# A change to a kernel

A Trainium2 kernel in raw Bass. Each change is traced through the code before it is run; then its result is given, and at the end why.

## The inputs

From the reference program:

~~~python
kernel_name = 'mk_macaron_d1_jaxref_r8_69a2a2'
_drawn_inputs = setup_inputs
def setup_inputs(seed: int=0):
    np.random.seed(seed)
    _w = jnp.asarray
    def _L0_attn_setup():
        import jax, jax.numpy as jnp
        import numpy as np
        COSINE_SIM_SCALE = 8.0
        LN_EPS = 1e-05
        HEADS = 8
        def _l2norm(t, eps=1e-12):
            return t * jax.lax.rsqrt(jnp.sum(t * t, axis=-1, keepdims=True) + eps)
        key = jax.random.key(seed)
        k1, k2, k3 = jax.random.split(key, 3)
        b, n, dim = (2, 256, 128)
        inner = 64
        return {'x': jax.random.normal(k1, (b, n, dim), dtype=jnp.float32), 'ln_w': jnp.ones((dim,), dtype=jnp.float32), 'ln_b': jnp.zeros((dim,), dtype=jnp.float32), 'w_qkv': jax.random.normal(k2, (dim, 3 * inner), dtype=jnp.float32) * 0.02, 'w_out': jax.random.normal(k3, (inner, dim), dtype=jnp.float32) * 0.02}
    _L0_attn_in = _L0_attn_setup()
    def _L0_ffn_setup():
        import jax, jax.numpy as jnp
        import numpy as np
        TEMPERATURE = 0.5
        CAPACITY_FACTOR = 1.25
        TOP_K = 1
        key = jax.random.key(seed)
        ks = jax.random.split(key, 5)
        B, S, D, H, E = (4, 256, 128, 256, 8)
        s = 0.02
        return {'x': jax.random.normal(ks[0], (B, S, D), jnp.float32), 'gate_w': jax.random.normal(ks[1], (E, D), jnp.float32) * s, 'gate_b': jnp.zeros((E,), jnp.float32), 'rms_w': jnp.ones((E,), jnp.float32), 'w1': jax.random.normal(ks[2], (E, D, H), jnp.float32) * s, 'b1': jnp.zeros((E, H), jnp.float32), 'w2': jax.random.normal(ks[3], (E, H, D), jnp.float32) * s, 'b2': jnp.zeros((E, D), jnp.float32)}
    _L0_ffn_in = _L0_ffn_setup()
    _d = {'L0_attn_x': _L0_attn_in['x'], 'L0_attn_ln_w': _L0_attn_in['ln_w'], 'L0_attn_ln_b': _L0_attn_in['ln_b'], 'L0_attn_w_qkv': _L0_attn_in['w_qkv'], 'L0_attn_w_out': _L0_attn_in['w_out'], 'L0_ffn_gate_w': _L0_ffn_in['gate_w'], 'L0_ffn_gate_b': _L0_ffn_in['gate_b'], 'L0_ffn_rms_w': _L0_ffn_in['rms_w'], 'L0_ffn_w1': _L0_ffn_in['w1'], 'L0_ffn_b1': _L0_ffn_in['b1'], 'L0_ffn_w2': _L0_ffn_in['w2'], 'L0_ffn_b2': _L0_ffn_in['b2']}
    _x0 = _d['L0_attn_x']
    _d['L0_attn_x'] = jax.random.normal(jax.random.fold_in(jax.random.key(seed), 1), (2, 1024, 128), dtype=_x0.dtype)
    del _x0
    return _d
def setup_inputs(seed=0):
    import zlib
    import numpy as np
    out = dict(_drawn_inputs(seed))
    spreads = {'L0_attn_ln_w': (1.0, 0.6),
     'L0_attn_ln_b': (0.0, 0.8),
     'L0_ffn_gate_b': (0.0, 0.8),
     'L0_ffn_rms_w': (1.0, 0.6),
     'L0_ffn_b1': (0.0, 0.1),
     'L0_ffn_b2': (0.0, 0.1)}
    factors = {'L0_attn_w_qkv': 4.813, 'L0_attn_w_out': 4.617, 'L0_ffn_gate_w': 8.0}
    for name, (base, spread) in spreads.items():
        noise = np.random.default_rng([zlib.crc32(name.encode()), seed]).standard_normal(out[name].shape)
        drawn = base * np.exp(spread * noise) if base else spread * noise
        out[name] = jnp.asarray(drawn.astype(out[name].dtype))
    for name, factor in factors.items():
        out[name] = (out[name] * factor).astype(out[name].dtype)
    return out
~~~

## The kernel

This version passes the check below. Parts that the changes do not touch are left out, as marked.

~~~python
from contextlib import ExitStack
import concourse.bass as bass
import numpy as np
from concourse import mybir
from concourse.alu_op_type import AluOpType as ALU
P = 128
BATCH, SEQ, DIM = 2, 1024, 128
TOKENS = BATCH * SEQ
TILES = TOKENS // P
GROUP_TILES = 4
GROUP = GROUP_TILES * P
GROUPS = TOKENS // GROUP
# ... lines 13 to 22 left out
QUADS = 2
ROW = 32
HALF = P // 2
SPREAD = ROW // QUADS
BLOCKS = GROUP // ROW
SCALE = 8.0
# ... lines 29 to 31 left out
S_SETS = 3
CORNER_SLOTS = 4
P_SLOTS = 8
PV_LAG = 3
PV_CLOSER = 35
FFN, ATT = 0, 1
Q_GROUPS = SEQ // GROUP
TURNS = 2 * (GROUPS - 1)
LAST = GROUPS - 1
# ... lines 41 to 65 left out
def score_items(q_group):
    full = [[(kt, 0, GROUP, 0)] for kt in range(GROUP_TILES * q_group)]
    d = GROUP_TILES * q_group
    later = [[(d, 64, 448, 0), (d + 3, 448, 64, 448)], [(d + 1, 192, 320, 0), (d + 2, 320, 192, 320)]]
    corners = [(d + i, P * i, HALF, HALF * (i // 2)) for i in range(GROUP_TILES)]
    return full + later + [corners]
def build(nc, x, ln_w, ln_b, w_qkv, w_out, gate_w, gate_b, rms_w, w1, b1, w2, b2, out):
# ... lines 73 to 79 left out
    with ctx:
        def sb(name, shape, dt=f32):
            return ctx.enter_context(nc.sbuf_tensor(name, shape, dt))
        def sem(name):
            return ctx.enter_context(nc.semaphore(name))
# ... lines 85 to 136 left out
        probs = sb("probs", [P, P_SLOTS, 2, GROUP])
# ... lines 138 to 142 left out
        turned_dram = [nc.dram_tensor(f"turned{n}", (P, GROUP), f32, kind="Internal").ap() for n in range(TURNS)]
        ps = ctx.enter_context(nc.psum_tensor("ps", [P, 8, GROUP], f32))
        x_in = [sem(f"x_in{g}") for g in range(GROUPS)]
        small_in, b2_in, rows_in, wqkv_in, wout_in = (sem(n) for n in ("small_in", "b2_in", "rows_in", "wqkv_in", "wout_in"))
        w1_in = [sem(f"w1_in{k}") for k in range(WEIGHT_PARTS)]
        w2_in = [sem(f"w2_in{k}") for k in range(WEIGHT_PARTS)]
        out_stored = sem("out_stored")
        const_self, const_ready = sem("const_self"), sem("const_ready")
        small_t, cols_ready = sem("small_t"), sem("cols_ready")
        first_half_t, first_half_hi = sem("first_half_t"), sem("first_half_hi")
        x_in_first, var_first, rstd_first = sem("x_in_first"), sem("var_first"), sem("rstd_first")
        w1_hi_ready, w1_ready = sem("w1_hi_ready"), sem("w1_ready")
        w2_hi_ready, w2_ready = sem("w2_hi_ready"), sem("w2_ready")
        bn_done, mv_done, var_done, rstd_done, xn_done, ln_t, xf_done = (
            [sem(f"{n}_{kind}") for kind in ("ffn", "att")]
            for n in ("bn_done", "mv_done", "var_done", "rstd_done", "xn_done", "ln_t", "xf_done"))
        hi_done, xT_ready = sem("hi_done"), sem("xT_ready")
        gate_mm, gate_logits_done, gate_self, gate_rms_done, gate_shifted, gate_tanh_done, gate_ready = (
            sem(n) for n in ("gate_mm", "gate_logits_done", "gate_self", "gate_rms_done", "gate_shifted", "gate_tanh_done",
                             "gate_ready"))
        up_done, gelu_done, h_hi_done, split_done, down_done = (
            sem(n) for n in ("up_done", "gelu_done", "h_hi_done", "split_done", "down_done"))
        cols_zero = sem("cols_zero")
        y_evac, y_t, resid = sem("y_evac"), sem("y_t"), sem("resid")
        qkv_mm, qkv_copied, sq_done, seed_done, newton_done, qkn_done, hi16_done, stack_done = (
            sem(n) for n in ("qkv_mm", "qkv_copied", "sq_done", "seed_done", "newton_done", "qkn_done", "hi16_done",
                             "stack_done"))
        stacks_in = [sem(f"stacks_in{p}") for p in range(GROUPS)]
# ... lines 171 to 177 stand in the diff
        job_filled, job_emptied = sem("job_filled"), sem("job_emptied")
        turned, bounced, early_hi = sem("turned"), sem("bounced"), sem("early_hi")
        features_in = {F: sem(f"features_in{F}") for F in range(GROUPS + 1, 2 * GROUPS)}
        y_in = {F: sem(f"y_in{F}") for F in range(GROUPS, 2 * GROUPS - 1)}
        units = [(b, qg, quad) for b in range(BATCH) for qg in range(Q_GROUPS) for quad in range(QUADS)]
        steps = []
        for u, (b, qg, quad) in enumerate(units):
            items = score_items(qg)
            for k, item in enumerate(items):
                for pair in range(2):
                    steps.append(dict(unit=u, b=b, qg=qg, quad=quad, pair=pair, item=item, first=(k == 0),
                                      last=(k == len(items) - 1), local=k, corners=(k == len(items) - 1),
                                      diagonal=any(kt >= GROUP_TILES * qg for kt, *_ in item)))
        masks_until, n_masks = [], 0
        for st in steps:
            n_masks += 2 if st["diagonal"] else 0
            masks_until.append(n_masks)
        quad_steps = len(steps) // 2
        quads_until_unit = [max(i for i, st in enumerate(steps) if st["unit"] == u) // 2 + 1 for u in range(len(units))]
        last_quad = [n - 1 for n in quads_until_unit]
        halves = ((0, 1), (2, 3))
        SEED_OPS = 4
        pairs = len(units) // QUADS
        first_of_pair = [0] + [quads_until_unit[QUADS * i - 1] for i in range(1, pairs)]
        q1, q2, q3 = first_of_pair[1:]
        jobs = [(q1, "ln", LAST), (q1 + 2, "project", (0, 0)), (q1 + 4, "project", (0, 1)),
                (q1 + 5, "qkv", 0), (q1 + 7, "qkv", 1), (q2 + 3, "ffn_ln", 0),
                (q2 + 5, "project", (1, 0)), (q3, "project", (1, 1)),
                (q3 + 2, "project", (2, 0)), (q3 + 4, "project", (2, 1)),
                (quad_steps, "project", (pairs - 1, None))]
        assert len({at for at, *_ in jobs}) == len(jobs)
        job_number = {(kind, arg): n for n, (_, kind, arg) in enumerate(jobs)}
        gate_at = {q2 + 4: GROUPS, quad_steps - 3: GROUPS + 1}
        LATER_GATES = {0: GROUPS + 1, 2: GROUPS + 2, 3: GROUPS + 3}
        TANH_AT = 62
        def gate_of(layer, g):
# ... lines 214 to 223 stand in the diff
            at = jobs[n][0]
            return 13 - output_bank(steps[2 * min(at, quad_steps - 1)]["unit"] // QUADS)
        def pair_of_job(n):
            return steps[2 * min(jobs[n][0], quad_steps - 1)]["unit"] // QUADS
        by_dma = [("features", F) for F in range(GROUPS + 1, 2 * GROUPS)] + [("y", F) for F in range(GROUPS, 2 * GROUPS - 1)]
        turn_number = {what: n for n, what in enumerate(by_dma)}
        ALL_LANDED = 16 * P // ROW
        EARLY = GROUPS, GROUPS + 1
        def landing_slot(n):
            return w_raw[:, GROUP * n:GROUP * n + GROUP]
        def features(F):
            return xf[:, FFN, :] if F <= GROUPS else landing_slot(F - GROUPS - 1)
        def y_rows(F):
            return landing_slot(F - 1)
        def hi_until(F):
            return F + 1 if F < GROUPS else F + 1 - len(EARLY)
        def makes_features(F):
            return F + 1 if F < LAST else F + 2 if F in EARLY else None
        def pv_until(k):
            return k + 1 - (PV_LAG if k < PV_CLOSER else PV_LAG - 1)
        def v_part(quad):
            return slice(SPREAD * quad, SPREAD * quad + HEAD_DIM)
        def v_of(tiles, quad):
            return v_ones[:, tiles, 4 * quad:4 * quad + 4, v_part(quad)]
        def vector_rounds(layer, c, F):
            ends = isinstance(F, int) and F == 2 * GROUPS - 1 and c == CHUNKS - 1
            return c in VECTOR_ROUNDS[layer] and not ends
        def rounded_until(layer, F, c):
            first, second = (len(chunks) for chunks in VECTOR_ROUNDS)
            here = sum(i <= c for i in VECTOR_ROUNDS[layer])
            return first * F + here if layer == 0 else second * F + (first - second) * GROUPS + here
        def ffn_groups(eng, layer, group):
            for g in range(GROUPS):
                group(g)
        def schedule(layer, g):
            if layer == 1:
# ... lines 260 to 266 stand in the diff
        def corner_probs():
            return w_raw[:, V_CORNERS:].rearrange("p (s n h q) -> p s n h q", s=CORNER_SLOTS, n=GROUP_TILES, h=2)
        def corner_slot(unit, pair):
            return (2 * unit + pair) % CORNER_SLOTS
        def v_columns(qkv, quad):
            at = 2 * INNER + INNER // QUADS * quad
            return qkv[:, :, at:at + INNER // QUADS].rearrange("p t (h d) -> p t h d", h=4)
        def zero_fill(eng, tiles, done):
            eng.memset(v_ones[:, tiles, 0:4, HEAD_DIM + 1:ROW], 0.0).then_inc(done, 1)
            eng.memset(v_ones[:, tiles, 4:8, 0:SPREAD], 0.0).then_inc(done, 1)
            eng.memset(v_ones[:, tiles, 4:8, SPREAD + HEAD_DIM + 1:ROW], 0.0).then_inc(done, 1)
        def qkv_banks(p):
            return (BANK_KT, BANK_QT) if p == LAST - 1 else (BANK_QT, BANK_KT)
        def stack_words(stack):
            return stack[:, :, :].rearrange("p h r -> p (h r)").bitcast(f32)
        def newton_steps(p):
            return 3 if p >= LAST - 1 else 4
        def newton_until(p):
            return 3 * sum(newton_steps(i) for i in range(p + 1))
        def inverse_lengths(eng, p, rounds=range(3)):
            eng.wait_ge(seed_done, SEED_OPS * p + SEED_OPS)
            for step in rounds:
                done = newton_until(p - 1) + newton_steps(p) * step
                if done:
                    eng.wait_ge(newton_done, done)
                eng.tensor_tensor(newton[:, :], rnorm[:, :], rnorm[:, :], ALU.mult).then_inc(newton_done, 1)
                eng.wait_ge(newton_done, done + 1)
                eng.tensor_tensor(newton[:, :], newton[:, :], ss[:, :], ALU.mult).then_inc(newton_done, 1)
# ... lines 295 to 334 left out
        def _(sp):
# ... lines 336 to 367 left out
            def bounce(what, dst, done):
# ... lines 369 to 372 left out
                rows = turned_dram[n].rearrange("(u v) (i w z) -> w v i u z", v=ROW, w=P // ROW, z=ROW)
                for w in range(P // ROW):
                    sp.dma_start(dst[ROW * w:ROW * w + ROW, :].rearrange("p (i u z) -> p i u z", i=GROUP_TILES, z=ROW),
                                 rows[w]).then_inc(done, 16)
# ... lines 377 to 380 left out
            for parity, rows in enumerate((bottoms, tops)):
                unused = corner_probs()[rows, :, :, parity, :].rearrange("p s n q -> p (s n) q")
                nothing = o_scaled[rows, 0:2, :].rearrange("p b r -> p (b r)").unsqueeze(1)
                sp.dma_start(unused, nothing.to_broadcast([HALF, CORNER_SLOTS * GROUP_TILES, HALF])).then_inc(corners_zero, 16)
            v_by_parity = v_ones[:, :, :, :].rearrange("p (a b) h r -> p b a (h r)", b=2)
            for p in range(GROUPS):
# ... lines 387 to 390 left out
                for parity, rows in enumerate((tops, bottoms)):
                    sp.dma_start(v_corners()[rows, 2 * p:2 * p + 2, :, :].rearrange("p a h r -> p a (h r)"),
# ... lines 393 to 408 left out
        def _(pe):
            def ln_transpose(kind, n, others):
# ... lines 411 to 413 left out
                for i in range(GROUP_TILES):
                    m = pe.transpose(ps[:, BANK_LN, P * i:P * i + P], xn[:, kind, i, :], ident[:, :])
                m.then_inc(ln_t[kind], 1)
            def first_transposes(half, done):
                for i in halves[half]:
                    pe.wait_ge(xn_done[FFN], i + 1)
                    m = pe.transpose(ps[:, FIRST_BANKS[half], P * i:P * i + P], xn[:, FFN, i, :], ident[:, :])
                m.then_inc(done, 1)
            def gate_product(F, bank=BANK_GATE):
# ... lines 423 to 430 left out
                for strip in range(P // ROW):
                    m = pe.matmul(ps[ROW * strip:ROW * strip + ROW, bank, 0:GROUP_TILES * ROW],
                                  cols[:, COL_GATE:COL_GATE + ROW], tokens[:, strip, :, :], start=True, stop=True)
                m.then_inc(gate_mm, 1)
            def up(layer, F, c, g):
# ... lines 436 to 438 left out
                bank = ps[:, BANK_H + c % RING, :]
# ... lines 440 to 456 left out
            def down(layer, F, c):
                starts = isinstance(F, int) and F == 0 and c % 4 == 0
                w = slice(P * c, P * c + P)
                y = ps[:, BANK_Y, :]
# ... lines 461 to 472 left out
            def y_transposes(F, bank=BANK_YT, ln_groups=GROUPS, att_groups=LAST):
# ... lines 474 to 480 left out
                for i in range(GROUP_TILES):
                    m = pe.transpose(ps[:, bank, P * i:P * i + P], yT[:, P * i:P * i + P], ident[:, :])
                m.then_inc(y_t, 1)
            def ffn_group(layer, g):
                F = GROUPS * layer + g
                last = isinstance(g, int) and g == LAST
# ... lines 487 to 489 left out
                for c in range(CHUNKS):
# ... lines 491 to 494 left out
                    if c + LAG >= CHUNKS and not last:
# ... lines 496 to 510 left out
                    if operands and c == at["ln_transpose"] and not last:
# ... lines 512 to 517 left out
                    if operands and last and c == at["first_scores"]:
                        pe.wait_ge(stacks_in[0], 32)
                        pe.wait_ge(gelu_done, CHUNKS * GROUPS - 2)
                        scores(0)
                    if operands and last and c >= at["att_qkv"]:
                        if c == at["att_qkv"]:
                            pe.wait_ge(gelu_done, CHUNKS * GROUPS)
                        scores(1 + c - at["att_qkv"])
                    if operands and 1 <= g < LAST and c == at["att_qkv"]:
                        qkv_products(g - 1)
            def qkv_products(p):
                if p == 0:
                    pe.wait_ge(wqkv_in, 16)
                pe.wait_ge(xf_done[ATT], p + 1)
                pe.wait_ge(gate_logits_done, p + 2)
                if p:
                    pe.wait_ge(qkv_copied, p)
                for i in range(GROUP_TILES):
                    m = pe.matmul(ps[:, qkv_banks(p)[i // 2], 192 * (i % 2):192 * (i % 2) + 192], xf[:, ATT, P * i:P * i + P],
                                  wqkv_sb[:, :], start=True, stop=True)
                m.then_inc(qkv_mm, 1)
            def third_products(half):
                p = LAST - 1
                if half == 0:
                    pe.wait_ge(xf_done[ATT], p + 1)
                    pe.wait_ge(gate_logits_done, GROUPS)
                    pe.wait_ge(qkv_copied, p)
                for i in halves[half]:
                    m = pe.matmul(ps[:, qkv_banks(p)[half], 192 * (i % 2):192 * (i % 2) + 192], xf[:, ATT, P * i:P * i + P],
                                  wqkv_sb[:, :], start=True, stop=True)
                m.then_inc(qkv_mm if half else third_mm, 1)
# ... lines 549 to 566 stand in the diff
                pair = st["unit"] // QUADS
                bank = output_bank(pair)
                opens, closes = st["first"] and st["quad"] == 0, st["last"] and st["quad"] == QUADS - 1
                if opens and pair == 0:
                    pe.wait_ge(third_copied, 1)
                if opens and pair == 1:
                    pe.wait_ge(resid, GROUP_TILES * GROUPS)
                if opens and pair > 1:
                    pe.wait_ge(job_emptied, sum(at < k for at, *_ in jobs))
                    pe.wait_ge(gate_logits_done, GROUPS + sum(quad < k for quad in gate_at))
                if st["diagonal"]:
                    pe.wait_ge(mask_done, masks_until[s + 1])
                else:
                    pe.wait_ge(exp_done, s + 2)
                if st["corners"]:
                    pe.wait_ge(corners_zero, 32)
                    pe.wait_ge(corners_in[Q_GROUPS * st["b"] + st["qg"]], 32)
                    first_pair = (SEQ // P * st["b"] + GROUP_TILES * st["qg"]) // 2
                    opening = st["qg"] == 0 and st["quad"] == 0
                    parts = [(0, slice(0, 1)), (0, slice(1, 2)), (1, slice(0, 2))] if opening else [(0, slice(0, 2)), (1, slice(0, 2))]
                    for n, tiles in parts:
                        for j in range(4):
                            where = ps[ROW * j:ROW * j + ROW, bank, 2 * P * n:2 * P * n + 2 * P].rearrange("p (b q) -> p b q", b=2)
                            m = pe.matmul(where[:, tiles, 0:HALF], v_corners()[:, first_pair + n, 4 * st["quad"] + j, :],
                                          corner_probs()[:, corner_slot(st["unit"], j // 2), 2 * (j % 2) + n, tiles, :],
                                          start=False, stop=(closes and n == 1))
                else:
                    for n, (kt, q0, width, at) in enumerate(st["item"]):
                        for j in range(4):
                            m = pe.matmul(ps[ROW * j:ROW * j + ROW, bank, q0:q0 + width],
                                          v_ones[:, SEQ // P * st["b"] + kt, 4 * st["quad"] + j, :],
                                          probs[:, (s + j // 2) % P_SLOTS, j % 2, at:at + width],
                                          start=(opens and n == 0), stop=False)
                m.then_inc(pv_done, 1)
            def fill(n):
                at, kind, arg = jobs[n]
                bank = ps[:, job_bank(n), :]
# ... lines 604 to 611 left out
                if kind in ("ln", "ffn_ln"):
                    norm = ATT if kind == "ln" else FFN
                    pe.wait_ge(xn_done[norm], GROUP_TILES * (LAST + 1 if kind == "ln" else GROUPS + 1))
                    for i, tile in enumerate(tiles):
# ... lines 616 to 620 left out
                elif kind == "project":
                    pair, half = arg
                    pe.wait_ge(o_ready, pair + 1)
# ... lines 624 to 626 left out
            def keep_busy(times):
                for _ in range(times):
                    pe.matmul(ps[:, BANK_H + RING - 1, 0:P], ones[:, :], ones[:, :], start=True, stop=True)
            pe.wait_ge(const_self, 1)
            keep_busy(WARM_UP)
            pe.wait_ge(const_ready, 1)
            first_transposes(0, first_half_t)
            keep_busy(2)
            first_transposes(1, ln_t[FFN])
            pe.wait_ge(small_in, 64)
            pe.transpose(ps[:, BANK_GATE, 0:SMALL], small[:, :], ident[0:SMALL, 0:SMALL])
            pe.wait_ge(b2_in, 16)
            pe.matmul(ps[:, BANK_GATE, COL_B2:COL_B2 + 1], b2_sb[:, :], ones[0:EXPERTS, 0:1],
                      start=True, stop=True).then_inc(small_t, 1)
            keep_busy(2)
            for c in range(LAG):
                up(0, 0, c, 0)
            ffn_groups(nc.tensor, 0, lambda g: ffn_group(0, g))
            pe.wait_ge(wout_in, 16 * HEADS)
            next_job = 0
            def scores_of(s):
                st = steps[s]
                if st["first"] and s % 2 == 0:
                    pe.wait_ge(stacks_in[Q_GROUPS * st["b"] + st["qg"]], 32)
                if s == 4:
                    pe.wait_ge(resid, GROUP_TILES * LAST)
                    pe.wait_ge(xf_done[ATT], LAST)
                    pe.wait_ge(y_evac, GROUPS)
                    pe.wait_ge(xf_done[FFN], GROUPS)
                if s >= 4:
                    scores(s)
            def outputs(k):
                nonlocal next_job
# ... lines 660 to 666 stand in the diff
                        fill(next_job)
                        next_job += 1
                    if quad in gate_at:
# ... lines 670 to 684 stand in the diff
                    y_transposes(LAST, BANK_YT_LAST)
            outputs(quad_steps)
            outputs(quad_steps + 1)
            ffn_groups(nc.tensor, 1, lambda g: ffn_group(1, g))
            for i, bank in enumerate(END_BANKS):
                pe.wait_ge(y_evac, 2 * GROUPS + i)
                pe.transpose(ps[:, bank, P * i:P * i + P], yT[:, P * i:P * i + P], ident[:, :]).then_inc(y_t, 1)
        @block.scalar
        def _(act):
            def turned_features(F):
                act.wait_ge(ln_t[FFN], F + 1)
                act.wait_ge(xT_ready, F)
                act.wait_ge(gate_mm, F)
                nc.scalar.activation(xf[:, FFN, :], ps[:, BANK_LN, :], ACT.Copy).then_inc(xf_done[FFN], 1)
                act.wait_ge(xf_done[FFN], F + 1)
            def high_features(F):
                g = F % GROUPS
                if F < GROUPS:
                    turned_features(F)
                else:
                    act.wait_ge(features_in[F], ALL_LANDED)
                nc.scalar.activation(xT_hi[:, g * GROUP:g * GROUP + GROUP], features(F), ACT.Copy).then_inc(hi_done, 1)
            def affine_features(p):
                act.wait_ge(ln_t[ATT], p + 1)
                act.wait_ge(qkv_mm, p)
                nc.scalar.activation(xf[:, ATT, :], ps[:, BANK_LN, :], ACT.Identity, bias=cols[:, COL_LNB:COL_LNB + 1],
                                     scale=cols[:, COL_LNW:COL_LNW + 1]).then_inc(xf_done[ATT], 1)
            def qkv_halves(p):
                return [(half, ps[:, qkv_banks(p)[half], 0:384].rearrange("p (t c) -> p t c", t=2)) for half in range(2)]
# ... lines 714 to 718 left out
            def copy_qkv(p):
# ... lines 720 to 725 left out
                for half, qkv in qkv_halves(p):
                    for quad in range(QUADS):
                        last = nc.scalar.activation(v_of(slice(4 * p + 2 * half, 4 * p + 2 * half + 2), quad),
                                                    v_columns(qkv, quad), ACT.Copy)
                last.then_inc(qkv_copied, 1)
            def high_stacks(p):
                act.wait_ge(qkn_done, 2 * p + 2)
                if p:
                    act.wait_ge(stacks_in[p - 1], 32)
                for dst, which in high_parts():
                    nc.scalar.activation(dst, twice(which), ACT.Copy).then_inc(hi16_done, 1)
            def gate_tanh_of(F):
                act.wait_ge(gate_shifted, F + 1)
                nc.scalar.activation(gate_tanh[:, :, :], gate_tmp[:, :, :], ACT.Tanh, scale=-1.0).then_inc(gate_tanh_done, 1)
            def gelu(layer, F, c):
                n = CHUNKS * F + c
                act.wait_ge(up_done, n + 1)
                slot = c % RING
                bias = cols[:, COL_B1 + c:COL_B1 + c + 1]
                if not (isinstance(n, int) and n < RING):
                    act.wait_ge(split_done, n - RING + 1)
                    act.wait_ge(down_done, n - RING + 1)
                first = nc.scalar.activation(h[:, slot, :], ps[:, BANK_H + slot, :], ACT.Gelu, bias=bias)
                if not vector_rounds(layer, c, F):
                    nc.scalar.activation(h_hi[:, slot, :], ps[:, BANK_H + slot, :], ACT.Gelu, bias=bias).then_inc(gelu_done, 1)
                else:
                    first.then_inc(gelu_done, 1)
            def exp_scores(s):
                act.wait_ge(scores_done, s + 1)
                if s >= P_SLOTS:
                    act.wait_ge(pv_done, (s - P_SLOTS) // 2 + 1)
# ... lines 757 to 763 stand in the diff
                    act.wait_ge(y_t, F)
                if F > GROUPS:
                    act.wait_ge(turned, turn_number["y", F - 1] + 1)
                at_end = isinstance(F, int) and F == 2 * GROUPS - 1
                width = P if at_end else GROUP
                for q0 in range(0, GROUP, width):
                    nc.scalar.activation(yT[:, q0:q0 + width], ps[:, BANK_Y, q0:q0 + width], ACT.Identity,
                                         bias=cols[:, COL_B2:COL_B2 + 1]).then_inc(y_evac, 1)
            def ffn_group(layer, g):
                F = GROUPS * layer + g
                last = isinstance(g, int) and g == GROUPS - 1
                first = isinstance(g, int) and g == 0
                operands = layer == 0
                at = schedule(layer, g)
                for c in range(CHUNKS):
                    if layer == 0 and first and c in (1, 2, 5):
                        weight_hi((1, 2, 5).index(c) + 1)
                    if operands and last and c == CHUNKS - LAG:
                        nc.scalar.activation(table_use[:, 1:2], ones[:, 0:1], ACT.Exp)
                        exp_scores(0)
                        affine_features(g - 1)
                    if operands and last and c == CHUNKS - LAG + 1:
                        exp_scores(1)
                        exp_scores(2)
                    if c == CHUNKS - 1:
                        evacuate_y(F)
                    if c + LAG < CHUNKS:
                        gelu(layer, F, c + LAG)
                    elif not last:
# ... lines 793 to 795 left out
                            square_qk(g - 2)
                        if c == at["qk_copy"]:
                            copy_qkv(g - 2)
                        if c == at["qk_high"]:
                            high_stacks(g - 2)
                    if operands and 1 <= g < LAST and c == at["att_copy"]:
                        affine_features(g - 1)
                    if makes_features(F) and c == at["ln_copy"]:
                        high_features(makes_features(F))
                    if c == at["gate_tanh"] and gate_of(layer, g) is not None:
                        gate_tanh_of(gate_of(layer, g))
            def weight_hi(k):
                part = slice(PART * k, PART * k + PART)
                act.wait_ge(w2_in[k], 16)
                nc.scalar.activation(w2_hi[:, part], w2_raw[:, part], ACT.Copy).then_inc(w2_hi_ready, 1)
            act.wait_ge(const_self, 3)
            nc.scalar.activation(table_use[:, 0:1], ones[:, 0:1], ACT.Gelu)
            act.wait_ge(first_half_t, 1)
            nc.scalar.activation(xT_hi[:, 0:GROUP // 2], ps[:, BANK_LN, 0:GROUP // 2], ACT.Copy).then_inc(first_half_hi, 1)
            act.wait_ge(ln_t[FFN], 1)
            nc.scalar.activation(xT_hi[:, GROUP // 2:GROUP], ps[:, FIRST_BANKS[1], GROUP // 2:GROUP], ACT.Copy).then_inc(hi_done, 1)
            weight_hi(0)
            act.wait_ge(cols_ready, 1)
            for c in range(LAG):
                gelu(0, 0, c)
            act.wait_ge(xT_ready, 1)
            for half in range(2):
                part = slice(GROUP // 2 * half, GROUP // 2 * half + GROUP // 2)
# ... lines 824 to 830 stand in the diff
            for c in range(LAG):
                gelu(1, GROUPS, c)
            ffn_groups(nc.scalar, 1, lambda g: ffn_group(1, g))
            third = GROUP_TILES * LAST + halves[1][0]
            act.wait_ge(resid, GROUP_TILES * GROUPS + third + 1)
            nc.scalar.dma_start(out_d[:, third:third + 1, :], x_sb[:, third:third + 1, :]).then_inc(out_stored, 16)
        @block.vector
        def _(dve):
            def x_tile(g, i):
                return x_sb[:, ds(4 * g + i, 1), :].rearrange("p a d -> p (a d)")
            def stats(kind, g, tiles):
                for i in tiles:
                    dve.bn_stats(bn_part[:, kind, i, :], x_tile(g, i)).then_inc(bn_done[kind], 1)
            def wait_stats(kind, n):
                dve.wait_ge(bn_done[kind], GROUP_TILES * n + GROUP_TILES)
                dve.wait_ge(rstd_done[kind], n)
            def aggregate(kind, tiles=range(GROUP_TILES)):
                for i in tiles:
                    dve.bn_aggr(mean_var[:, kind, i, :], bn_part[:, kind, i, :]).then_inc(mv_done[kind], 1)
            def normalise(kind, n, g, tiles=range(GROUP_TILES)):
                dve.wait_ge(rstd_done[kind], n + 1)
                if n <= GROUPS:
                    dve.wait_ge(ln_t[kind], n)
                for i in tiles:
                    dve.tensor_scalar(xn[:, kind, i, :], x_tile(g, i), mean_var[:, kind, i, 0:1], rstd[:, kind, i:i + 1],
                                      ALU.subtract, ALU.mult).then_inc(xn_done[kind], 1)
            def per_tile(v):
                return v.unsqueeze(2).to_broadcast([P, GROUP_TILES, EXPERTS])
            def per_expert(v):
                return v.unsqueeze(1).to_broadcast([P, GROUP_TILES, EXPERTS])
            def gate_logits(F, bank=BANK_GATE):
                dve.wait_ge(gate_mm, F + 1)
                dve.transpose(gate_rows[:, :, :].rearrange("p t r -> p (t r)"),
                              ps[:, bank, 0:GROUP_TILES * ROW]).then_inc(gate_logits_done, 1)
# ... lines 865 to 919 left out
            def residual(F, g, tiles=range(GROUP_TILES), bank=BANK_YT, transposed=1):
# ... lines 921 to 926 left out
                for i in tiles:
                    xi = x_tile(g, i)
                    y = y_rows(F) if landed else ps[:, bank, :]
# ... lines 930 to 949 left out
            def copy_third():
                p = LAST - 1
                dve.wait_ge(qkn_done, 2 * p)
                for half, (made, copied) in enumerate(((third_mm, third_copied), (qkv_mm, qkv_copied))):
                    dve.wait_ge(made, p + 1 if half else 1)
                    qkv = ps[:, qkv_banks(p)[half], 0:384].rearrange("p (t c) -> p t c", t=2)
                    for quad in range(QUADS):
                        last = dve.tensor_copy(v_of(slice(4 * p + 2 * half, 4 * p + 2 * half + 2), quad), v_columns(qkv, quad))
# ... lines 958 to 970 left out
            def ffn_group(layer, g):
                F = GROUPS * layer + g
                last = isinstance(g, int) and g == LAST
# ... lines 974 to 978 left out
                for c in range(CHUNKS):
# ... lines 980 to 983 left out
                    elif not last:
# ... lines 985 to 1031 left out
                    if operands and last and c == CHUNKS - 1:
# ... lines 1033 to 1056 left out
            def first_halves():
                for half, landed in enumerate((x_in_first, x_in[0])):
# ... lines 1059 to 1062 left out
                    pair = slice(2 * half, 2 * half + 2)
                    dve.wait_ge(mv_done[FFN], 2 * half + 2)
                    dve.tensor_scalar(var_eps[:, FFN, pair], mean_var[:, FFN, pair, 1], LN_EPS, None,
# ... lines 1066 to 1084 left out
            def output(pair):
                dve.wait_ge(pv_done, quads_until_unit[QUADS * pair + QUADS - 1])
                dve.transpose(o_blocks[:, :, :].rearrange("p b r -> p (b r)"), ps[:, output_bank(pair), :]).then_inc(o_copied, 1)
                dve.wait_ge(o_copied, pair + 1)
                split_rows = o_blocks[:, :, :].rearrange("p b (q s) -> p b q s", q=QUADS)
                dve.reciprocal(rden[:, :, :], split_rows[:, :, :, HEAD_DIM]).then_inc(rden_done, 1)
                dve.wait_ge(rden_done, pair + 1)
                if pair == 0:
# ... lines 1093 to 1097 left out
                dve.wait_ge(o_scaled_done, pair + 1)
                if pair:
                    dve.wait_ge(job_filled, job_number["project", (pair - 1, 1)] + 1)
                dve.transpose(o_feat[:, :], o_scaled[:, :, :].rearrange("p b r -> p (b r)")).then_inc(o_ready, 1)
            def empty(n):
                _, kind, arg = jobs[n]
                bank = ps[:, job_bank(n), :]
# ... lines 1105 to 1109 left out
                elif kind == "qkv":
# ... lines 1111 to 1114 left out
                    for quad in range(QUADS):
                        last = dve.tensor_copy(v_of(slice(t0, t0 + 2), quad), v_columns(qkv, quad))
                    last.then_inc(job_emptied, 1)
# ... lines 1118 to 1122 left out
                elif kind == "project":
                    pair, half = arg
                    b, qg, _ = units[QUADS * pair]
# ... lines 1126 to 1140 left out
            for half, rounded in enumerate((first_half_hi, hi_done)):
                part = slice(GROUP // 2 * half, GROUP // 2 * half + GROUP // 2)
                dve.wait_ge(rounded, 1)
                low = dve.tensor_tensor(xT_lo[:, part], ps[:, FIRST_BANKS[half], part], xT_hi[:, part].bitcast(f32), ALU.subtract)
            low.then_inc(xT_ready, 1)
            dve.wait_ge(small_t, 1)
            dve.tensor_copy(cols[:, 0:SMALL + 1], ps[:, BANK_GATE, 0:SMALL + 1]).then_inc(cols_ready, 1)
# ... lines 1148 to 1160 left out
            for n, (at, kind, arg) in enumerate(jobs[:-1]):
# ... lines 1162 to 1201 left out
            for i, bank in enumerate(END_BANKS):
                residual(2 * GROUPS - 1, LAST, (i,), bank, transposed=i + 1)
        @block.gpsimd
        def _(pool):
# ... lines 1206 to 1226 left out
            def ffn_group(layer, g):
                F = GROUPS * layer + g
                last = isinstance(g, int) and g == LAST
# ... lines 1230 to 1253 left out
            pool.memset(stack_words(q_stack), 0.0).then_inc(const_self, 1)
            pool.memset(stack_words(k_stack), 0.0).then_inc(const_self, 1)
            pool.memset(wout_sb[:, :], 0.0).then_inc(const_self, 1)
            for quad in range(QUADS):
                one = SPREAD * quad + HEAD_DIM
                pool.memset(v_ones[:, :, 4 * quad:4 * quad + 4, one:one + 1], 1.0).then_inc(const_self, 1)
            pool.wait_ge(var_first, 1)
            pool.tensor_tensor(rstd[:, FFN, 0:2], var_eps[:, FFN, 0:2], neg_half[:, 0:1].to_broadcast([P, 2]),
                               ALU.pow).then_inc(rstd_first, 1)
            pool.wait_ge(var_done[FFN], 1)
            pool.tensor_tensor(rstd[:, FFN, 2:4], var_eps[:, FFN, 2:4], neg_half[:, 0:1].to_broadcast([P, 2]),
                               ALU.pow).then_inc(rstd_done[FFN], 1)
            zero_fill(pool, slice(TILES // 2, TILES), const_self)
            pool.wait_ge(w2_hi_ready, 1)
            pool.wait_ge(xn_done[FFN], GROUP_TILES)
            pool.tensor_tensor(w2_lo[:, 0:PART], w2_raw[:, 0:PART], w2_hi[:, 0:PART].bitcast(f32),
                               ALU.subtract).then_inc(w2_ready, 1)
            ffn_group(0, 0)
            for g in range(1, GROUPS):
                ffn_group(0, g)
            for s, st in enumerate(steps):
                if not st["diagonal"]:
                    continue
                pool.wait_ge(exp_done, s + 1)
                if st["corners"]:
                    if st["unit"] < 2:
                        pool.wait_ge(w1_ready, WEIGHT_PARTS)
                        pool.wait_ge(w2_ready, WEIGHT_PARTS)
# ... lines 1282 to 1288 stand in the diff
                                           channel_multiplier=-1).then_inc(mask_done, 1)
                    pool.wait_ge(mask_done, masks_until[s])
                else:
                    for _, _, _, at in st["item"]:
                        region = probs[:, s % P_SLOTS, :, at:at + HALF]
                        pool.affine_select(region, region, [[0, 2], [1, HALF]], ALU.is_ge, 0.0, base=HALF,
                                           channel_multiplier=-1).then_inc(mask_done, 1)
                if s == 7:
                    ln_twice(LAST)
                if s == 2 * last_quad[2] + 1:
                    ln_once(GROUPS)
                if s == 2 * last_quad[5] + 1:
                    gate_root(GROUPS)
                    ln_once(GROUPS + 1)
                if s == 2 * last_quad[6] + 1:
                    ln_once(GROUPS + 2)
            ffn_groups(nc.gpsimd, 1, lambda g: ffn_group(1, g))
_INPUTS = ["L0_attn_x", "L0_attn_ln_w", "L0_attn_ln_b", "L0_attn_w_qkv", "L0_attn_w_out", "L0_ffn_gate_w", "L0_ffn_gate_b",
           "L0_ffn_rms_w", "L0_ffn_w1", "L0_ffn_b1", "L0_ffn_w2", "L0_ffn_b2"]
def kernel(**inputs):
    import concourse.bacc as bacc
    from concourse.bass_utils import run_bass_kernel_spmd
    nc = bacc.Bacc("TRN2", target_bir_lowering=False, num_devices=1)
    arrays, args = {}, []
    for name in _INPUTS:
        a = np.ascontiguousarray(inputs[name])
        arrays[f"in_{name}"] = a
        args.append(nc.dram_tensor(f"in_{name}", a.shape, mybir.dt.from_np(a.dtype), kind="ExternalInput").ap())
# ... lines 1317 to 1319 left out
~~~

## The check

Each version is built for the chip and then run in the instruction-level simulator with its race detector on. The run must end, and the outputs must be finite and agree with the reference within bounds. A version can fail by a data race, a semaphore race, a deadlock, NaN or inf, wrong values, a read of memory that it has not written, or a refusal by the build. The simulator fills memory that was never written with NaN and refuses most reads of bytes that still belong to an earlier tile. The race detector takes semaphore waits and drains, with what follows from them, as order. Queue order serves between TensorE's matmuls and transposes, except in the row-tile case below; on another engine it does not order a compute instruction's write after an earlier compute instruction's read, whatever the distance. It also counts as data races, when nothing orders them, two engines on one PSUM bank and 32-partition quadrant, reads included; two matmuls from different row tiles of one tiling mode into one bank and quadrant; and two Pool instructions in which different Q7 cores both read or both write the same 16 partitions, the cores being counted from each operand's start partition. A wait on an engine's compute instruction covers its earlier compute instructions. Most reads of SBUF or PSUM bytes last written under another tensor's name are refused, padding included.

## Change 1, to the kernel above

~~~diff
--- before.py
+++ after.py
@@ -171,7 +171,7 @@
         scores_done, exp_done, mask_done, pv_done = (sem(n) for n in ("scores_done", "exp_done", "mask_done", "pv_done"))
         v_zero = sem("v_zero")
         third_mm, third_copied = sem("third_mm"), sem("third_copied")
-        corners_zero = sem("corners_zero")
+        corners_zero, corner_scores = sem("corners_zero"), sem("corner_scores")
         corners_in = [sem(f"corners_in{p}") for p in range(GROUPS)]
         o_copied, rden_done, o_scaled_done, o_ready = sem("o_copied"), sem("rden_done"), sem("o_scaled_done"), sem("o_ready")
         o_zero = sem("o_zero")
@@ -214,10 +214,16 @@
             return g if layer == 0 else LATER_GATES.get(g)
         def gate_product_of(layer, g):
             return g if layer == 0 else LATER_GATES.get(g) if g else None
+        issued = [s for s, st in enumerate(steps) if not (st["corners"] and st["pair"])]
+        place = {s: r for r, s in enumerate(issued)}
+        def exps_until(s):
+            return s + 2 if steps[s]["corners"] else s + 1
         def score_set(s):
-            return s % 2 if s < 4 else (s - 2) % S_SETS
+            r = place[s]
+            return r % 2 if r < 4 else (r - 2) % S_SETS
         def set_reader(s):
-            return s - 2 if s in (2, 3) else None if s == 4 or s < 2 else s - S_SETS
+            r = place[s]
+            return issued[r - 2] if r in (2, 3) else None if r == 4 or r < 2 else issued[r - S_SETS]
         def output_bank(pair):
             return 7 - pair % 2
         def job_bank(n):
@@ -260,7 +266,8 @@
                 return AT_FIRST if g == 0 else AT_END if g == LAST else AT_SECOND
             return (AT_ZERO, AT_ONE, AT_THIRD, AT_LAST)[g]
         def step_width(s):
-            return max(at + width for _, _, width, at in steps[s]["item"])
+            width = max(at + width for _, _, width, at in steps[s]["item"])
+            return 2 * width if steps[s]["corners"] else width
         V_CORNERS = TILES // 2 * HEADS * ROW
         def v_corners():
             return w_raw[:, 0:V_CORNERS].rearrange("p (a h r) -> p a h r", a=TILES // 2, h=HEADS)
@@ -549,18 +556,26 @@
             def scores(s):
                 st = steps[s]
                 if set_reader(s) is not None:
-                    pe.wait_ge(exp_done, set_reader(s) + 1)
-                for n, (kt, q0, width, at) in enumerate(st["item"]):
+                    pe.wait_ge(exp_done, exps_until(set_reader(s)))
+                products = [(st["pair"], n, 0) for n in range(len(st["item"]))]
+                if st["corners"]:
+                    products = [(pair, n, P * pair) for pair in range(2) for n in range(GROUP_TILES)]
+                for pair, n, offset in products:
+                    kt, q0, width, at = st["item"][n]
                     p = Q_GROUPS * st["b"] + st["qg"]
                     kp, k0 = Q_GROUPS * st["b"] + kt // GROUP_TILES, P * (kt % GROUP_TILES)
                     first_row, keys = (HALF * (n % 2), HALF) if st["corners"] else (0, P)
                     for hd in range(2):
-                        j = 2 * st["pair"] + hd
+                        j = 2 * pair + hd
+                        if pair == 1 and st["corners"] and n == 0 and hd == 0:
+                            pe.wait_ge(corner_scores, st["unit"] + 1)
                         rows = slice(ROW * j, ROW * j + ROW)
-                        m = pe.matmul(ps[first_row:first_row + keys, 2 * score_set(s) + hd, at:at + width],
+                        m = pe.matmul(ps[first_row:first_row + keys, 2 * score_set(s) + hd, offset + at:offset + at + width],
                                       kT[rows, kp, st["quad"], k0:k0 + keys],
                                       qT[rows, p, st["quad"], q0:q0 + width], start=True, stop=True)
-                m.then_inc(scores_done, 1)
+                    if st["corners"] and pair == 0 and n == GROUP_TILES - 1:
+                        m.then_inc(corner_scores, 1)
+                m.then_inc(scores_done, 2 if st["corners"] else 1)
             def pv(k):
                 s = 2 * k
                 st = steps[s]
@@ -660,7 +675,7 @@
                 for quad in range(max(pv_until(k - 1), 0), pv_until(k)):
                     if quad == quad_steps - 1:
                         for c in range(LAG):
-                            pe.wait_ge(exp_done, len(steps) - 2 + c // 2 + 1)
+                            pe.wait_ge(exp_done, len(steps))
                             up(1, GROUPS, c, 0)
                     pv(quad)
                     if jobs[next_job][0] == quad:
@@ -670,15 +685,12 @@
                         pe.wait_ge(job_emptied, next_job)
                         gate_product(gate_at[quad], 13 - output_bank(steps[2 * quad]["unit"] // QUADS))
             for k in range(quad_steps):
-                short = steps[2 * k]["last"] and k < quad_steps - 1
                 if k == PV_LAG - 1:
                     third_products(0)
                 scores_of(2 * k)
-                if short:
-                    outputs(k)
-                scores_of(2 * k + 1)
-                if not short:
-                    outputs(k)
+                if not steps[2 * k]["corners"]:
+                    scores_of(2 * k + 1)
+                outputs(k)
                 if k == PV_LAG - 1:
                     third_products(1)
                 if k == PV_LAG:
@@ -757,7 +769,7 @@
                 width = step_width(s)
                 bank = 2 * score_set(s)
                 nc.scalar.activation(probs[:, s % P_SLOTS, :, 0:width], ps[:, bank:bank + 2, 0:width], ACT.Exp,
-                                     scale=SCALE).then_inc(exp_done, 1)
+                                     scale=SCALE).then_inc(exp_done, 2 if steps[s]["corners"] else 1)
             def evacuate_y(F):
                 act.wait_ge(down_done, CHUNKS * F + CHUNKS)
                 if 0 < F <= GROUPS:
@@ -824,7 +836,7 @@
                 copied = nc.scalar.activation(xf[:, FFN, part], ps[:, FIRST_BANKS[half], part], ACT.Copy)
             copied.then_inc(xf_done[FFN], 1)
             ffn_groups(nc.scalar, 0, lambda g: ffn_group(0, g))
-            for s in range(3, len(steps)):
+            for s in issued[3:]:
                 exp_scores(s)
                 if s == TANH_AT:
                     gate_tanh_of(GROUPS)
@@ -1282,7 +1294,7 @@
                     else:
                         pool.wait_ge(pv_done, quads_until_unit[st["unit"] - 2])
                     for n, rows in enumerate((slice(0, HALF), slice(HALF, P))):
-                        packed = probs[rows, s % P_SLOTS, :, 0:P]
+                        packed = probs[rows, (s - st["pair"]) % P_SLOTS, :, P * st["pair"]:P * st["pair"] + P]
                         spread = corner_probs()[rows, corner_slot(st["unit"], st["pair"]), :, n, :]
                         pool.wait_ge(mask_done, masks_until[s] - 2 + n)
                         pool.affine_select(spread, packed, [[0, GROUP_TILES], [1, HALF]], ALU.is_ge, 0.0, base=0,
~~~

### Trace

1. The hunks, in order.
- Adds semaphore `corner_scores`.
- Adds `issued` (steps without the pair-1 corner step), `place`, `exps_until`; `score_set` and `set_reader` count by place (PSUM banks 0 to 5).
- `step_width` doubles for corner steps: `max(at + width)` = 64 + 64 = 128 becomes 256.
- `scores`: a corner step issues both pairs into banks `2 * score_set(s) + hd`, pair 1 at column offset 128, with a `corner_scores` wait between; `scores_done` rises by 2.
- `outputs`: the wait before `up(1, GROUPS, c, 0)` becomes `exp_done >= len(steps)`.
- Main PE loop: no `scores_of(2 * k + 1)` for corners; `outputs(k)` always last.
- `exp_scores`: `exp_done` rises by 2 for corners; ScalarE loops over `issued[3:]`.
- Pool: `packed` reads slot `s - pair`, columns `P * pair` onward.

2. Numbering. qg 0 has 3 items (6 steps), qg 1 has 7 items (14 steps). Units span steps 0-5, 6-11, 12-25, 26-39, 40-45, 46-51, 52-65, 66-79. There are 80 steps and 40 quads. Corner steps are 4/5, 10/11, 24/25, 38/39, 44/45, 50/51, 64/65, 78/79. `issued` holds 72 entries: 0,1,2,3,4,6,7,8,9,10,12,... `TANH_AT` = 62 is a "later" step of unit 6 and stays in `issued`. The Pool loop still visits all 80 steps, so `s == 7` and the `2 * last_quad[...] + 1` hooks still fire.

3. Score sets by place: r0 set 0, r1 set 1, r2 set 0, r3 set 1, r4 (s=4) set 2, r5 (s=6) set 0 with reader issued[2]=2, r6 (s=7) set 1 with reader 3, r7 (s=8) set 2 with reader 4, which waits `exp_done >= 6`. For r ≥ 5 the sets of r and r−3 agree. `place[s]` is only looked up for issued steps: `scores(0..3)` in `ffn_group`, `scores_of(2k)`, `scores_of(2k+1)` for non-corners, and ScalarE's `exp_scores` for 0, 1, 2 and for `issued[3:]`. No lookup of 5 or 79 is printed.

4. Row tiles in one bank. Is a second row tile now writing a bank that another row tile is writing? For s=4, pair 0 writes bank 4 from rows 0:32 (j=0) and bank 5 from rows 32:64. Pair 1 writes bank 4 from rows 64:96 and bank 5 from rows 96:128, on the same quadrants (`first_row` 0 or 64, 64 keys). The Trainium skill, "PSUM — Partial Sum Buffer", says that different row tiles must be kept apart on one bank by software. The last pair-0 matmul (n=3, hd=1) carries `m.then_inc(corner_scores, 1)`. `pe.wait_ge(corner_scores, st["unit"] + 1)` stands before the first pair-1 matmul. One increment per unit gives exact values 1 to 8, and a wait on an engine's compute instruction covers its earlier compute instructions. The two pairs are ordered.

5. Coverage of the exp read. Each pair writes, per bank, rows 0:64 and 64:128 at `at` 0 and 64, so columns 0:128. Pair 1 adds 128:256. Every matmul has `start=True`, which clears bits and not data, so pair 0's columns survive. `ps[:, bank:bank + 2, 0:256]` is fully written before ScalarE reads it. The increments sit on different matmuls, `corner_scores` on pair 0's last and `scores_done` on pair 1's last.

6. Semaphore values. After the corner step 4, `scores_done` goes 4 → 6 and `exp_done` goes 4 → 6. Waits on values that are now stepped over:
- `act.wait_ge(scores_done, s + 1)` for s=4 waits for 5.
- `pool.wait_ge(exp_done, s + 1)` for s=4 waits for 5 and for s=5 waits for 6.

Can two increments meet the wait for 5? Only the single +2 crosses it, so one instruction satisfies it. The remaining waits land exactly. `exps_until` gives s+2 for corners, and `pv` waits `exp_done >= s + 2` only for non-diagonal quads, where both steps are non-corner. The final count is 80 = `len(steps)`, which the hunk-5 wait reaches after exp(78). The Trainium skill, "Trainium Kernel Development and Optimization", gives 1 as the compute increment. It does not say how an increment of 2 is built, and this step leaves that point open.

7. Readers of `probs`. Exp(4) writes slot 4, columns 0:256 of both heads. Pool at s=4 reads slot 4, columns 0:128, with shape [64, 2, 128], which is 256 elements and matches the pattern 4 × 64. Pool at s=5 reads slot (5−1)=4, columns 128:256, which hold heads 2 and 3. These go to `corner_slot(unit, 1)`, which `pv` reads for `j // 2 == 1`. The data lands where it is expected, after `exp_done >= 6`.

8. Slot reuse. Exp(12) overwrites slot 4 and waits `pv_done >= (12-8)//2 + 1 = 3`, that is pv(2). Pv(2) is s=4 and waits `mask_done >= masks_until[5]`, which covers both Pool reads of slot 4. Slot 5 is now skipped by step 5. Exp(13) waits for the same `pv_done >= 3`, and slot 5 had no earlier user. In the middle, exp(24) writes slot 0 and waits `pv_done >= 9`, where pv(8) reads slots 0 and 1 for steps 16 and 17. At the end, exp(78) writes slot 6 and waits pv(35), the reader of step 70. Each overwrite follows its last reader.

9. Progress. Exp(2k) and exp(2k+1) need `pv_done >= k-3`. `pv_until(k-1)` = k−3 for k−1 < 35, issued in `outputs(k-1)` before `scores(2k)`. `scores` waits on an exp three places back, whose scores are already issued. Pv of a corner quad q needs Pool masks of 2q+1, which need exp(2q), earlier than the pv by the lag. For units ≥ 2, Pool waits `pv_done >= quads_until_unit[unit-2]`, an earlier quad. At the end, pv(39) comes in `outputs(41)` (`pv_until(41)` = 40), after `scores(78)`. No cycle appears.

10. Banks shared with non-attention users, now that sets shift in time. Set 2 is still first written at s=4, behind the four waits in `scores_of`, with the wider columns in the same banks 4 and 5. Previously s=5 wrote set 0 before `outputs(2)` and `third_products(1)`. Now set 0 is next written at s=6, later. `y_transposes(LAST, BANK_YT_LAST)` at k=3 follows `scores(6)` and `scores(7)`, which now use sets 0 and 1 instead of 1 and 2. The values of `BANK_YT_LAST`, `BANK_QT`, `BANK_KT` and `BANK_H` are left out. All three sets cycle from k=2 on, and no printed value places these users in banks 0 to 5. At the end, r=71 gives s=78 set 0 and r=70 gives s=77 set 2. The `up(1, ...)` wait on `exp_done >= 80` now covers every exp, so the layer-1 writes into score banks follow all ScalarE reads. `BANK_Y` and later layer-1 banks come after that wait in PE order.

11. Removed block. Dropping `short` removes no wait. It only fixed the order of `outputs(k)` against `scores_of(2k+1)`, which no longer exists for corner quads. For k=39 the order is `scores_of(78)`, then `outputs(39)`.

12. Weighing. No printed line shows an unordered access, a cycle or an unwritten read. The riskiest new access is pair 1's matmul from another row tile into the bank that pair 0 just wrote, closed by `pe.wait_ge(corner_scores, st["unit"] + 1)`. Residual risks are the increments of 2 with waits at 5-type values, and bank constants that are left out. The version is expected to pass.

Verdict before the run: it passes the check (chance of passing: 70 in 100).

### Result

The version passed the check. It also gave the right result on a Trainium2 chip.

## Why change 1 passed

A near version failed with a data race:

~~~text
PsumBankConflict: PSUM bank conflict (core 0): PE WRITE(ps) and the earlier PE WRITE(ps) both use PSUM bank 4, partitions 0-31, and nothing orders them: the earlier instruction is PE instruction #486 and engine PE is only synchronized with PE instructions through #475. PSUM collision: two Tensor Engine matmuls from different row tiles (stationary operands at SBUF partitions 0 and 64, tiling mode 32x64) write the same PSUM bank quadrant (partitions 0-63 and 0-63) without ordering. The PE array runs different row tiles of one tiling mode concurrently; on trn2 this is NRT error 1004 (PSUM_COLLISION) at 4 or more fp32 columns per matmul and silently wrong sums at 1-2 columns.
[cut]
~~~

From that version to this one:

~~~diff
--- before.py
+++ after.py
@@ -172,5 +172,5 @@
         v_zero = sem("v_zero")
         third_mm, third_copied = sem("third_mm"), sem("third_copied")
-        corners_zero = sem("corners_zero")
+        corners_zero, corner_scores = sem("corners_zero"), sem("corner_scores")
         corners_in = [sem(f"corners_in{p}") for p in range(GROUPS)]
         o_copied, rden_done, o_scaled_done, o_ready = sem("o_copied"), sem("rden_done"), sem("o_scaled_done"), sem("o_ready")
@@ -568,8 +568,12 @@
                     for hd in range(2):
                         j = 2 * pair + hd
+                        if pair == 1 and st["corners"] and n == 0 and hd == 0:
+                            pe.wait_ge(corner_scores, st["unit"] + 1)
                         rows = slice(ROW * j, ROW * j + ROW)
                         m = pe.matmul(ps[first_row:first_row + keys, 2 * score_set(s) + hd, offset + at:offset + at + width],
                                       kT[rows, kp, st["quad"], k0:k0 + keys],
                                       qT[rows, p, st["quad"], q0:q0 + width], start=True, stop=True)
+                    if st["corners"] and pair == 0 and n == GROUP_TILES - 1:
+                        m.then_inc(corner_scores, 1)
                 m.then_inc(scores_done, 2 if st["corners"] else 1)
             def pv(k):
~~~

The most exposed place is `scores` on a corner step, where both pairs now write one score set. For s=4 the set is (4 − 2) % 3 = 2, banks 4 and 5. With `hd` = 0, pair 0 takes `kT` rows 0:32 (j=0) and pair 1 takes rows 64:96 (j=2). Both write bank 4, partitions 0-63 when `first_row` is 0, in different columns.

The deciding rule comes from the Trainium skill, "PSUM — Partial Sum Buffer": software must keep matmuls from different row tiles of one tiling mode apart on one bank and quadrant. The message states the same rule. Queue order does not cover this case.

The near version lacks `corner_scores`. Its message names bank 4, stationary operands at partitions 0 and 64, tiling mode 32x64 and partitions 0-63, which fits j=0 against j=2, likely at s=4, the first corner step.

In this version `m.then_inc(corner_scores, 1)` sits on pair 0's last matmul. `pe.wait_ge(corner_scores, st["unit"] + 1)` precedes pair 1's first matmul and covers all earlier pair-0 matmuls. In the kernel before the change the same matmul line issued one pair per step, each head in its own bank, and a set's reuse waited on `exp_done`. The near version on a chip: not run.

The trace in hindsight. Step 4 decided it: rows 0:32 against 64:96 in bank 4, closed by `pe.wait_ge(corner_scores, st["unit"] + 1)`, the lines the near version lacks.

Step 10 is false in "s=5 wrote set 0 before `outputs(2)`": at k=2 step 4 is `last`, so `short` held and `outputs(k)` came before `scores_of(2 * k + 1)`; s=5 followed `outputs(2)`.

The passes in the simulator and on the chip settle step 6's doubt: increments of 2 build, and waits at 5 raise no semaphore race. Step 10 rested on left-out values of `BANK_YT_LAST`, `BANK_QT`, `BANK_KT` and `BANK_H`; the detector found no conflict there.

To carry over. When a change packs matmuls of one tiling mode whose operands start in different row tiles into one PSUM bank and quadrant, check for something that orders the two sets: a TensorE wait before the first of the second that covers the last matmul of the first set, as from a semaphore increment on that matmul, or an explicit drain. Disjoint columns and queue order do not separate them.
